# Reordered start-up constants, a rewritten pair-count prefix and earlier totals, and spread-out weight preparation in the GNN and expert-routing stage

A Trainium2 kernel in raw Bass, reviewed for correctness before it was run.

## The reference

~~~python
import numpy as np
import jax
import jax.numpy as jnp
def _softmax(x, axis=-1):
    return jax.nn.softmax(x, axis=axis)
def _gelu(x):
    return jax.nn.gelu(x, approximate=True)
def _silu(x):
    return jax.nn.silu(x)
def _sigmoid(x):
    return jax.nn.sigmoid(x)
def _layernorm(x, axis=-1, eps=1e-05):
    m = jnp.mean(x, axis=axis, keepdims=True)
    v = jnp.var(x, axis=axis, keepdims=True)
    return (x - m) / jnp.sqrt(v + eps)
def _scatter_add(tgt, idx, src, axis=0):
    return tgt.at[idx].add(src)
def _segment_sum(src, seg, n):
    return jax.ops.segment_sum(src, seg, n)
kernel_name = 'mk_adj_ffn_d1_adj_r2_2a3826'
def setup_inputs(seed: int=0):
    np.random.seed(seed)
    _w = jnp.asarray
    def _rec_inputs():
        import jax
        import jax.numpy as jnp
        _gk = jax.random.key(seed)
        x = -0.0002928 + 1 * jax.random.normal(jax.random.fold_in(_gk, 1), (64, 128, 128), jnp.float32)
        _a = jax.random.bernoulli(jax.random.fold_in(_gk, 2), 0.03125, (64, 128, 128))
        _a = jnp.logical_or(_a, jnp.swapaxes(_a, -1, -2))
        _a = jnp.logical_or(_a, jnp.eye(128, dtype=bool))
        adj = _a.astype(jnp.int32)
        return (x, adj)
    x, adj = _rec_inputs()
    def _L0_gnn_setup():
        import jax, jax.numpy as jnp
        import numpy as np
        key = jax.random.key(seed)
        k1, k2, k3, k4 = jax.random.split(key, 4)
        B, N, F, U = (8, 1024, 128, 128)
        x = jax.random.normal(k1, (B, N, F), dtype=jnp.float32)
        adj = jax.random.randint(k2, (B, N, N), 0, 2, dtype=jnp.int32)
        W_msg = jax.random.normal(k3, (F, U), dtype=jnp.float32) / np.sqrt(F)
        W_upd = jax.random.normal(k4, (F, U), dtype=jnp.float32) / np.sqrt(F)
        bias = jnp.zeros((U,), dtype=jnp.float32)
        return {'x': x, 'adj': adj, 'W_msg': W_msg, 'W_upd': W_upd, 'bias': bias}
    _L0_gnn_all = _L0_gnn_setup()
    _L0_gnn_in = {k: v for k, v in _L0_gnn_all.items() if k in ('W_msg', 'W_upd', 'bias')}
    del _L0_gnn_all
    def _L0_ffn_setup():
        import jax, jax.numpy as jnp
        import numpy as np
        TOP_K = 2
        LN_EPS = 1e-05
        key = jax.random.key(seed)
        ks = jax.random.split(key, 8)
        B, S, D, E, H = (16, 512, 128, 8, 512)
        x = jax.random.normal(ks[0], (B, S, D), dtype=jnp.float32)
        Wr = jax.random.normal(ks[1], (D, E), dtype=jnp.float32) * 0.1
        br = jnp.zeros((E,), dtype=jnp.float32)
        ln_g = jnp.ones((E, D), dtype=jnp.float32)
        ln_b = jnp.zeros((E, D), dtype=jnp.float32)
        W1 = jax.random.normal(ks[2], (E, D, H), dtype=jnp.float32) * (1.0 / np.sqrt(D))
        b1 = jnp.zeros((E, H), dtype=jnp.float32)
        W2 = jax.random.normal(ks[3], (E, H, D), dtype=jnp.float32) * (1.0 / np.sqrt(H))
        b2 = jnp.zeros((E, D), dtype=jnp.float32)
        return {'x': x, 'Wr': Wr, 'br': br, 'ln_g': ln_g, 'ln_b': ln_b, 'W1': W1, 'b1': b1, 'W2': W2, 'b2': b2}
    _L0_ffn_all = _L0_ffn_setup()
    _L0_ffn_in = {k: v for k, v in _L0_ffn_all.items() if k in ('Wr', 'br', 'ln_g', 'ln_b', 'W1', 'b1', 'W2', 'b2')}
    del _L0_ffn_all
    return {'x': x, 'adj': adj, 'L0_gnn_W_msg': _L0_gnn_in['W_msg'], 'L0_gnn_W_upd': _L0_gnn_in['W_upd'], 'L0_gnn_bias': _L0_gnn_in['bias'], 'L0_ffn_Wr': _L0_ffn_in['Wr'], 'L0_ffn_br': _L0_ffn_in['br'], 'L0_ffn_ln_g': _L0_ffn_in['ln_g'], 'L0_ffn_ln_b': _L0_ffn_in['ln_b'], 'L0_ffn_W1': _L0_ffn_in['W1'], 'L0_ffn_b1': _L0_ffn_in['b1'], 'L0_ffn_W2': _L0_ffn_in['W2'], 'L0_ffn_b2': _L0_ffn_in['b2']}
def reference(x, adj, L0_gnn_W_msg, L0_gnn_W_upd, L0_gnn_bias, L0_ffn_Wr, L0_ffn_br, L0_ffn_ln_g, L0_ffn_ln_b, L0_ffn_W1, L0_ffn_b1, L0_ffn_W2, L0_ffn_b2):
    import jax
    import jax.numpy as jnp
    def _L0_gnn_ref(x, adj, W_msg, W_upd, bias):
        import jax, jax.numpy as jnp
        import numpy as np
        a = adj.astype(x.dtype)
        h = jnp.einsum('bnf,fu->bnu', x, W_msg)
        msg_sum = jnp.einsum('bij,biu->bju', a, h)
        deg = jnp.sum(a, axis=1)
        messages = jnp.where(deg[..., None] > 0, msg_sum / jnp.maximum(deg, 1.0)[..., None], 0.0)
        out = jnp.einsum('bnf,fu->bnu', x, W_upd) + messages + bias
        return jax.nn.relu(out)
    def _L0_ffn_ref(x, Wr, br, ln_g, ln_b, W1, b1, W2, b2):
        import jax, jax.numpy as jnp
        import numpy as np
        TOP_K = 2
        LN_EPS = 1e-05
        B, S, D = x.shape
        N = B * S
        xt = x.reshape(N, D)
        logits = xt @ Wr + br
        probs = jax.nn.softmax(logits, axis=-1)
        top_p, top_idx = jax.lax.top_k(probs, TOP_K)
        weights = top_p / top_p.sum(axis=-1, keepdims=True)
        mu = xt.mean(axis=-1, keepdims=True)
        var = ((xt - mu) ** 2).mean(axis=-1, keepdims=True)
        xn = (xt - mu) * jax.lax.rsqrt(var + LN_EPS)
        xe = xn[None, :, :] * ln_g[:, None, :] + ln_b[:, None, :]
        h = jax.nn.gelu(jnp.einsum('end,edh->enh', xe, W1) + b1[:, None, :], approximate=False)
        y = jnp.einsum('enh,ehd->end', h, W2) + b2[:, None, :]
        y_tok = jnp.transpose(y, (1, 0, 2))
        sel = jnp.take_along_axis(y_tok, top_idx[:, :, None], axis=1)
        out = (weights[:, :, None] * sel).sum(axis=1)
        return out.reshape(B, S, D)
    x = x + _L0_gnn_ref(_layernorm(x, axis=-1), adj, L0_gnn_W_msg, L0_gnn_W_upd, L0_gnn_bias)
    x = x + _L0_ffn_ref(_layernorm(x, axis=-1), L0_ffn_Wr, L0_ffn_br, L0_ffn_ln_g, L0_ffn_ln_b, L0_ffn_W1, L0_ffn_b1, L0_ffn_W2, L0_ffn_b2)
    return x
_drawn_inputs = setup_inputs
def setup_inputs(seed=0):
    import zlib
    import numpy as np
    out = dict(_drawn_inputs(seed))
    spreads = {'L0_gnn_bias': (0.0, 0.1),
     'L0_ffn_br': (0.0, 0.1),
     'L0_ffn_ln_g': (1.0, 0.2),
     'L0_ffn_ln_b': (0.0, 0.1),
     'L0_ffn_b1': (0.0, 0.1),
     'L0_ffn_b2': (0.0, 0.1)}
    factors = {}
    for name, (base, spread) in spreads.items():
        noise = np.random.default_rng([zlib.crc32(name.encode()), seed]).standard_normal(out[name].shape)
        drawn = base * np.exp(spread * noise) if base else spread * noise
        out[name] = jnp.asarray(drawn.astype(out[name].dtype))
    for name, factor in factors.items():
        out[name] = (out[name] * factor).astype(out[name].dtype)
    return out
~~~

## The kernel before

This version passed the check below.

Parts that the change does not touch are left out, as marked.

~~~python
import numpy as np
import concourse.bass as bass
from concourse import mybir
from contextlib import ExitStack
F32, F16, BF16, I32 = mybir.dt.float32, mybir.dt.float16, mybir.dt.bfloat16, mybir.dt.int32
ALU = mybir.AluOpType
ACT = mybir.ActivationFunctionType
AX = mybir.AxisListType
P = 128
B, N, D = 64, 128, 128
E, H = 8, 512
C = H // P
TOKENS = B * N
EPS = 1e-5
G = 8
HG = G // 2
STEPS = B // G
PAIRS = [(a, b) for a in range(E) for b in range(a + 1, E)]
NP = len(PAIRS)
SEG = TOKENS + P
PAD_SEG = NP * SEG
TILES = TOKENS // P + NP - 1
RING = 8
MU, RS, WA, WB, TOK, ROW = D, D + 1, D + 2, D + 3, D + 4, D + 8
BIG = -3.0e38
class Done:
# ... lines 27 to 32 left out
    def wait(self, mark):
        self.engine.wait_ge(self.sem, mark)
    def rebase(self, base):
        self.base, self.n = base, 0
def moe_gnn(nc, x, adj, W_msg, W_upd, bias, Wr, br, ln_g, ln_b, W1, b1, W2, b2, out):
    ctx = ExitStack()
    with ctx:
        def sb(name, shape, dt):
            return ctx.enter_context(nc.sbuf_tensor(name, shape, dt))
        def sem(name):
            return ctx.enter_context(nc.semaphore(name))
        rows = nc.dram_tensor("rows", (PAD_SEG + P, ROW), F32, kind="Internal").ap()
# ... lines 45 to 68 left out
        w2h = [sb(f"w2h{c}", [P, E, D], F16) for c in range(C)]
        w2l = [sb(f"w2l{c}", [P, E, D], F16) for c in range(C)]
        b1c = [sb(f"b1c{c}", [P, E], F32) for c in range(C)]
        small_rows = sb("small_rows", [2 * E + E * C, P], F32)
        small_cols = sb("small_cols", [P, 2 * E + E * C], F32)
        b2row = sb("b2row", [2, E, D], F32)
        b2sc = sb("b2sc", [2, E, D], F32)
        b2hi = sb("b2hi", [2, E, D], F16)
        b2t = sb("b2t", [P, E, D], F16)
        b2hi32 = sb("b2hi32", [2, E, D], F32)
        halfsel = sb("halfsel", [2, 1], F32)
        ones2 = sb("ones2", [P, P], F16)
        b1s = sb("b1s", [P, C, E], F32)
        gsc = sb("gsc", [P, E], F32)
        amax = sb("amax", [P, 4], F32)
        amax_all = sb("amax_all", [P, 4], F32)
        amw = sb("amw", [P, E], F32)
        sc = sb("sc", [P, 16], F32)
        X = sb("X", [P, 3, G, D], F32)
        ADJ = sb("ADJ", [P, 2, G, N], I32)
        AF = sb("AF", [P, 2, G, N], F32)
        XN = sb("XN", [P, 2, G, D], F32)
        XNT = sb("XNT", [P, 2, HG * P], F32)
        UH = sb("UH", [P, G, 2 * D + 1], F32)
        T = sb("T", [P, 2, HG, D], F32)
        SR = sb("SR", [P, 4, G, ROW], F32)
        XT = sb("XT", [P, G, D], F32)
        XTT = sb("XTT", [P, 2, HG * P], F32)
# ... lines 97 to 104 left out
        ve2 = sb("ve2", [P, 2, G], F32)
        r2 = sb("r2", [P, 2, G], F32)
        dg = sb("dg", [P, 4, G], F32)
        L = sb("L", [P, 4, G, E], F32)
        rt = sb("rt", [P, 20, G], F32)
        oh = sb("oh", [P, G, NP], BF16)
        pre = sb("pre", [P, G + 1, NP], BF16)
        rk = sb("rk", [P, G, NP], F32)
        pos = sb("pos", [P, 2, G], I32)
        cntf = sb("cntf", [P, NP], F32)
        cnti = sb("cnti", [P, NP], I32)
        ntf = sb("ntf", [P, NP], F32)
        inc = sb("inc", [P, 2, NP], F32)
        tw = sb("tw", [P, 4, NP], F32)
        fld = sb("fld", [P, 4], F32)
        experts = sb("experts", [1, P, 4], I32)
        tile_row = sb("tile_row", [1, P], I32)
        fill = sb("fill", [1, NP], I32)
        R = sb("R", [P, RING, ROW], F32)
# ... lines 124 to 131 left out
        bank = [ctx.enter_context(nc.psum_tensor(f"bank{i}", [P, 512], F32)) for i in range(8)]
# ... lines 133 to 156 left out
        total_done, fld_ready, fld_row = sem("total_done"), sem("fld_ready"), sem("fld_row")
        tab_ready, fill_ready, padded = sem("tab_ready"), sem("fill_ready"), sem("padded")
        weights_ready = sem("weights_ready")
        r_in = [sem(f"r_in{i}") for i in range(RING)]
        xs_ready, xtb_done, xh_ready, xl_ready = sem("xs_ready"), sem("xtb_done"), sem("xh_ready"), sem("xl_ready")
        z_done, g_ready, h_ready, y_done = sem("z_done"), sem("g_ready"), sem("h_ready"), sem("y_done")
        o_ready = sem("o_ready")
        passed = sem("passed")
        stored = [sem(f"stored{i}") for i in range(RING)]
        block = ctx.enter_context(nc.Block())
        N_GNN_W = 7
        N_FFN_W = 6
        def wait_alone(eng, semaphore, value):
            eng.wait_ge(semaphore, value)
            eng.sem_inc(passed, 1)
        def live(j, lag, n):
            return not isinstance(j, int) or 0 <= j - lag < n
        def late(j, k):
            return not isinstance(j, int) or j - k >= 0
        def stage_a(step):
            for j in range(-2, STEPS + 2):
                step(j)
        def group(n):
            return 0 <= n < STEPS
        UH_BANK = (2, 0, 1, 2)
        def messages_of(g):
            return bank[3 + g // 3][:, g % 3 * (D + 1):(g % 3 + 1) * (D + 1)]
        B_FIRST = RING
        B_LAST = B_FIRST + (TILES - 3 - B_FIRST) // RING * RING
# ... lines 186 to 199 left out
        def pad_tails(eng, first, last):
            eng.wait_ge(fill_ready, 1)
            for p in range(first, last, 4):
                ends = nc.values_load_multi_w_load_instructions(
                    fill[0:1, p:p + 4], engines=[eng.engine], min_val=0, max_val=PAD_SEG - P,
                    skip_runtime_bounds_check_because="a segment holds all tokens and a tile more")[1]
                for at in ends:
                    eng.dma_start(rows[bass.ds(at, P), :], padrow[:, :]).then_inc(padded, 16)
        def load_experts(eng, t, n):
            return nc.values_load_multi_w_load_instructions(
# ... lines 210 to 212 left out
        def _(sp):
            for n in range(STEPS):
# ... lines 215 to 220 left out
                sp.dma_start(ADJ[:, n % 2], adj[n * G:(n + 1) * G].rearrange("g n f -> n g f"))\
                    .then_inc(adj_in[n % 2], 16)
            sp.wait_ge(consts, N_CONSTS)
            sp.dma_start(rows[PAD_SEG:PAD_SEG + P, :], padrow[:, :]).then_inc(padded, 16)
            pad_tails(sp, 0, NP // 2 // 4 * 4)
            for r in range(4):
                sp.wait_ge(scattered[r], 16 * G * len(range(r, STEPS, 4)))
            sp.wait_ge(padded, 16 * (NP + 1))
            sp.wait_ge(tab_ready, 7)
            def load_rows(t, th, q):
                if live(t, 0, TILES):
                    at = nc.values_load(tile_row[0:1, bass.ds(t, 1)], engines=[sp.engine], min_val=0, max_val=PAD_SEG,
                                        skip_runtime_bounds_check_because="a segment's row or that of the padding")
                    if late(t, RING):
                        wait_alone(sp, stored[q], 16 * th)
                    sp.dma_start(R[:, q], rows[bass.ds(at, P), :]).then_inc(r_in[q], 16)
            stage_b(sp, load_rows, TILES)
            for q in range(RING):
                sp.wait_ge(stored[q], 16 * len(range(q, TILES, RING)))
        @block.gpsimd
        def _(pool):
            n = [0]
            def const(instruction):
                instruction.then_inc(consts, 1)
                n[0] += 1
            def settle():
                pool.wait_ge(consts, n[0])
            const(pool.memset(ident[:], 0.0))
            const(pool.memset(UH[:, :, 2 * D:], 1.0))
            const(pool.memset(tri[:], 1.0))
            const(pool.memset(ones_b[:], 1.0))
            const(pool.memset(nhalf[:], -0.5))
            const(pool.memset(padrow[:], 0.0))
            const(pool.memset(pre[:], 0.0))
            const(pool.memset(SR[:], 0.0))
            const(pool.memset(b2t[:], 0.0))
            const(pool.memset(ones2[:], 0.0))
            const(pool.memset(amax[:], 0.0))
            settle()
            const(pool.affine_select(out=ident[:], in_=ident[:], compare_op=ALU.not_equal, fill=1.0, base=0,
                                     pattern=[[-1, P]], channel_multiplier=1))
            const(pool.affine_select(out=tri[:], in_=tri[:], compare_op=ALU.is_ge, fill=0.0, base=-1,
                                     pattern=[[1, P]], channel_multiplier=-1))
            const(pool.iota(rev[:], pattern=[[0, G], [-1, E]], base=E, channel_multiplier=0,
                            allow_small_or_imprecise_dtypes=True))
            off = 0
            for a in range(E - 1):
                k = E - 1 - a
                const(pool.iota(keys[:, :, off:off + k], pattern=[[0, G], [-1, k]],
                                base=E * (E - a) + E - (a + 1), channel_multiplier=0,
                                allow_small_or_imprecise_dtypes=True))
                const(pool.iota(exp_a[:, off:off + k], pattern=[[0, k]], base=a, channel_multiplier=0,
                                allow_small_or_imprecise_dtypes=True))
                const(pool.iota(exp_b[:, off:off + k], pattern=[[1, k]], base=a + 1, channel_multiplier=0,
                                allow_small_or_imprecise_dtypes=True))
                off += k
            const(pool.iota(rowb[:], pattern=[[0, G], [SEG, NP]], base=0, channel_multiplier=0,
                            allow_small_or_imprecise_dtypes=True))
            const(pool.iota(tcol[:], pattern=[[0, 1]], base=0, channel_multiplier=1,
                            allow_small_or_imprecise_dtypes=True))
            const(pool.iota(halfsel[:], pattern=[[0, 1]], base=0, channel_multiplier=1,
                            allow_small_or_imprecise_dtypes=True))
            const(pool.iota(tok[:], pattern=[[P, G]], base=0, channel_multiplier=1,
                            allow_small_or_imprecise_dtypes=True))
            const(pool.iota(padrow[:, TOK:TOK + 1].bitcast(I32), pattern=[[0, 1]], base=TOKENS,
                            channel_multiplier=0))
            assert n[0] == N_CONSTS, n[0]
            def scatter(n, graphs):
                if graphs[0] == 0:
                    pool.wait_ge(pos_ready, n + 1)
                for g in graphs:
                    pool.indirect_dma_start(rows[:, :], bass.IndirectOffsetOnAxis(ap=pos[:, n % 2, g:g + 1], axis=0),
                                            SR[:, n % 4, g, :], None).then_inc(scattered[n % 4], 16)
            def step(j):
                if group(j):
# ... lines 296 to 299 left out
                    pool.tensor_tensor(r2[:].rearrange("p a g -> p (a g)"), ve2[:].rearrange("p a g -> p (a g)"),
                                       nhalf[:], ALU.pow).then_inc(r2_ready, 1)
                    pool.wait_ge(r2_ready, 2 * j + 1)
                    pool.tensor_tensor(nm2[:, 1], nm2[:, 0], r2[:, 0], ALU.mult).then_inc(r2_ready, 1)
                if group(j - 2):
                    scatter(j - 2, range(HG))
                if group(j + 2):
                    pool.wait_ge(ve1_ready, 2 * (j + 3))
                    if j + 2 >= 1:
                        pool.wait_ge(xn_ready, G * (j + 2))
                    pool.tensor_tensor(r1[:], ve1[:], nhalf[:, 0:G], ALU.pow).then_inc(r1_ready, 1)
                    pool.wait_ge(r1_ready, 2 * (j + 2) + 1)
                    pool.tensor_tensor(nm1[:, 1], nm1[:, 0], r1[:], ALU.mult).then_inc(r1_ready, 1)
                if group(j - 2):
                    scatter(j - 2, range(HG, G))
                if j == 0:
                    pool.wait_ge(amax_in, 1)
                    pool.partition_all_reduce(amax_all[:], amax[:], P, RMAX).then_inc(amax_out, 1)
            stage_a(step)
            def normal(t, th, q):
# ... lines 320 to 324 left out
            def store(t, th, q):
                wait_alone(pool, o_ready, t + 1)
                pool.indirect_dma_start(
                    out[:, :], bass.IndirectOffsetOnAxis(ap=R[:, q, TOK:TOK + 1].bitcast(I32), axis=0),
                    o[:, q, :], None, bounds_check=TOKENS - 1, oob_is_err=False).then_inc(stored[q], 16)
            def tile(t, th, q):
                if isinstance(t, int) and t == 0:
# ... lines 332 to 336 left out
                    store(*near(t, th, q, -2))
            stage_b(pool, tile, TILES + 2)
        @block.scalar
        def _(act):
            act.dma_start(wgnn[:, 0:D], W_upd).then_inc(gnn_w, 16)
            act.dma_start(wgnn[:, D:], W_msg).then_inc(gnn_w, 16)
            for g in range(2):
                act.dma_start(bias_rows[:, g, :], bias.rearrange("(o d) -> o d", o=1).partition_broadcast(3))\
                    .then_inc(gnn_w, 16)
            act.dma_start(wr[:], Wr).then_inc(gnn_w, 16)
            act.dma_start(brb[:], br.rearrange("(o e) -> o e", o=1).partition_broadcast(P)).then_inc(gnn_w, 16)
            act.dma_start(b2row[:], b2.rearrange("(o e) d -> o e d", o=1).partition_broadcast(2)).then_inc(gnn_w, 16)
            act.dma_start(small_rows[0:E, :], ln_g).then_inc(ffn_w, 16)
            act.dma_start(small_rows[E:2 * E, :], ln_b).then_inc(ffn_w, 16)
            act.dma_start(small_rows[2 * E:, :], b1.rearrange("e (c p) -> (e c) p", p=P)).then_inc(ffn_w, 16)
            act.dma_start(w1f[:], W1.rearrange("e d h -> d e h")).then_inc(ffn_w, 16)
            for e in range(2):
                act.dma_start(w2f[:, e * 4:(e + 1) * 4], W2[e * 4:(e + 1) * 4].rearrange("e (c p) d -> p e c d", p=P))\
                    .then_inc(ffn_w, 16)
            def step(j):
                m = j + 1
                if group(m):
                    for h in range(2):
                        act.wait_ge(xnt_done, 2 * m + h + 1)
                        nc.scalar.activation(XNT[:, h], bank[h][:], ACT.Copy).then_inc(xnt_ready, 1)
                    for k in range(4):
                        act.wait_ge(uh_done, 4 * m + k + 1)
# ... lines 364 to 368 left out
                if group(j + 2):
                    n = j + 2
                    act.wait_ge(adj_in[n % 2], 16 * (n // 2 + 1))
                    if n >= 2:
                        act.wait_ge(msg_done, 3 * (n - 1))
                    nc.scalar.activation(AF[:, n % 2], ADJ[:, n % 2], ACT.Copy).then_inc(adj_f32, 1)
                if group(j):
                    act.wait_ge(r2_ready, 2 * (j + 1))
                    if j >= 1:
                        act.wait_ge(xt_done, 2 * j)
                    for g in range(G):
                        nc.scalar.activation(XT[:, g], SR[:, j % 4, g, 0:D], ACT.Identity, bias=nm2[:, 1, g:g + 1],
                                             scale=r2[:, 0, g:g + 1]).then_inc(xt_ready, 1)
                if group(j - 1):
                    act.wait_ge(gap_ready, j)
                    nc.scalar.activation(rt[:, 7], rt[:, 6], ACT.Exp).then_inc(ex_ready, 1)
                if group(j):
                    for h in range(2):
                        act.wait_ge(xt_done, 2 * j + h + 1)
                        nc.scalar.activation(XTT[:, h], bank[h][:], ACT.Copy).then_inc(xtt_ready, 1)
                if group(j + 2):
                    act.wait_ge(r1_ready, 2 * (n + 1))
                    if n >= 2:
                        act.wait_ge(xnt_done, 2 * (n - 1))
                    for g in range(G):
                        nc.scalar.activation(XN[:, n % 2, g], X[:, n % 3, g], ACT.Identity, bias=nm1[:, 1, g:g + 1],
                                             scale=r1[:, g:g + 1]).then_inc(xn_ready, 1)
                if j == 1:
                    act.wait_ge(scales_ready, 1)
                    for e in range(E):
                        nc.scalar.activation(w1f[:, e], w1f[:, e], ACT.Copy, scale=gsc[:, e:e + 1])\
                            .then_inc(w1_scaled, 1)
                    for c in range(C):
                        nc.scalar.activation(w2h[c][:], w2f[:, :, c], ACT.Copy, scale=sc[:, 4:5])\
                            .then_inc(high_ready, 1)
                    act.wait_ge(w1_scaled, E)
                    for c in range(C):
                        nc.scalar.activation(w1h[c][:], w1f[:, :, c * P:(c + 1) * P], ACT.Copy).then_inc(high_ready, 1)
            stage_a(step)
            pad_tails(act, NP // 2 // 4 * 4, NP)
            def tile(t, th, q):
                def high(t, q):
                    act.wait_ge(xtb_done, t + 1)
                    nc.scalar.activation(xh[:, q], bank[6 + q % 2][:, 0:P], ACT.Copy).then_inc(xh_ready, 1)
                def gelu(t, q, k, ex):
                    u = 2 * t + k
# ... lines 415 to 432 left out
                if live(t, 0, TILES):
                    gelu(t, q, 1, ex[1])
            stage_b(act, tile, TILES)
        @block.tensor
        def _(pe):
            mm = nc.tensor.matmul
            pe.wait_ge(consts, N_CONSTS)
            def small_columns():
                ns = 2 * E + E * C
                pe.wait_ge(ffn_w, 16 * N_FFN_W)
                nc.tensor.transpose(bank[7][:, 0:ns], small_rows[:, :], ident[0:ns, 0:ns]).then_inc(setup_pe, 1)
            def beta_products():
                pe.wait_ge(cols_ready, 1)
                for e in range(E):
                    for c in range(C):
                        mm(bank[7][:, c * E + e:c * E + e + 1], w1f[:, e, c * P:(c + 1) * P],
                           small_cols[:, E + e:E + e + 1], start=True, stop=True).then_inc(setup_pe, 1)
            def messages(m):
                if m >= 1:
                    pe.wait_ge(uh_ready, 4 * m)
                for h in range(2):
                    pe.wait_ge(xn_ready, G * m + HG * (h + 1))
                    for g in range(HG):
                        last = nc.tensor.transpose(bank[h][:, g * P:(g + 1) * P], XN[:, m % 2, h * HG + g, :], ident[:])
                    last.then_inc(xnt_done, 1)
                if m == 0:
                    pe.wait_ge(gnn_w, 16 * N_GNN_W)
                    pe.wait_ge(bias_ready, 1)
                for k in range(4):
# ... lines 462 to 469 left out
                    mm(to[:].rearrange("p (g d) -> p g d", g=2)[:, :, 0:D], ones_b[0:3, :], bias3[:], start=False,
                       stop=True).then_inc(uh_done, 1)
                pe.wait_ge(adj_f32, m + 1)
                if m >= 1:
# ... lines 474 to 479 left out
            def logits(j):
                for h in range(2):
                    pe.wait_ge(xt_ready, G * j + HG * (h + 1))
                    if h == 0:
                        pe.wait_ge(uh_ready, 4 * min(j + 2, STEPS))
                        if j == STEPS - 1:
                            pe.wait_ge(xtt_ready, 2 * j)
# ... lines 487 to 489 left out
                for h in range(2):
                    pe.wait_ge(xtt_ready, 2 * j + h + 1)
                    if j >= 1:
                        pe.wait_ge(lg_used, j)
                    for g in range(HG):
                        gg = h * HG + g
                        last = mm(bank[6][:, gg * E:(gg + 1) * E], XTT[:, h, g * P:(g + 1) * P], wr[:],
                                  start=True, stop=True)
                    last.then_inc(lg_done, 1)
            def ranks(n):
                pe.wait_ge(oh_ready, n + 1)
                if n >= 1:
                    pe.wait_ge(pos_ready, n)
                mm(bank[7][:, 0:G * NP], tri[:], oh[:].rearrange("p g n -> p (g n)"), start=True, stop=False)
                mm(bank[7][:, 0:G * NP], ones_b[:], pre[:, 0:G].rearrange("p g n -> p (g n)"), start=False,
                   stop=True).then_inc(rank_done, 1)
            def step(j):
                if group(j - 1):
                    logits(j - 1)
                if group(j - 2):
                    ranks(j - 2)
                if group(j + 1):
                    messages(j + 1)
                if j == -1:
                    small_columns()
                if j == 0:
                    beta_products()
            stage_a(step)
            pe.wait_ge(pos_ready, STEPS)
            mm(bank[7][:, 0:NP], ones_b[:], pre[:, 0], start=True, stop=True).then_inc(total_done, 1)
            pe.wait_ge(fld_ready, 1)
            for f in range(3):
                mm(bank[5][0:1, f * P:(f + 1) * P], fld[:, f:f + 1], ident[:], start=True, stop=True)\
                    .then_inc(fld_row, 1)
            pe.wait_ge(weights_ready, 1 + 2 * C)
            pe.wait_ge(tab_ready, 7)
            def turn(t, q):
                pe.wait_ge(xs_ready, t + 1)
                nc.tensor.transpose(bank[6 + q % 2][:, 0:P], xs[:, q % 2, :], ident[:]).then_inc(xtb_done, 1)
            def up(t, q, k, ex):
                z = 2 * (q % 2) + k
# ... lines 531 to 577 left out
                    turn(t + 2, (q + 2) % RING)
            stage_b(pe, tile, TILES + 2)
        @block.vector
        def _(v):
            ts, tt, stt = nc.vector.tensor_scalar, nc.vector.tensor_tensor, nc.vector.scalar_tensor_tensor
            done = Done(v, dve)
            v.wait_ge(consts, N_CONSTS)
            def bias_parts():
                for k in range(3):
                    done(ts(sel3[:, k:k + 1], tcol[0:3, :], float(k), None, ALU.is_equal))
                v.wait_ge(gnn_w, 16 * N_GNN_W)
                rest = bias_rows
                for k in range(3):
                    m = done(nc.vector.tensor_copy(bias_part[:, k], rest[:]))
                    done.wait(m)
# ... lines 593 to 599 left out
                done.wait(m)
                stt(bias3[:], bias_part[:, 2], sel3[:, 2:3], bias3[:], ALU.mult, ALU.add).then_inc(bias_ready, 1)
            def columns():
                v.wait_ge(setup_pe, 1)
                nc.vector.tensor_copy(small_cols[:], bank[7][:, 0:2 * E + E * C]).then_inc(cols_ready, 1)
            def scales():
                v.wait_ge(ffn_w, 16 * N_FFN_W)
                v.wait_ge(gnn_w, 16 * N_GNN_W)
                m = done(nc.vector.tensor_reduce(amw[:], w1f[:], AX.X, ALU.max, apply_absolute_value=True))
                done(nc.vector.tensor_reduce(amax[:, 1:2], w2f[:].rearrange("p e c d -> p (e c d)"), AX.X, ALU.max,
                                             apply_absolute_value=True))
                done(nc.vector.tensor_reduce(amax[0:2, 3:4], b2row[:].rearrange("p e d -> p (e d)"), AX.X, ALU.max,
                                             apply_absolute_value=True))
                done.wait(m)
                v.wait_ge(cols_ready, 1)
                m = done(tt(amw[:], amw[:], small_cols[:, 0:E], ALU.mult))
                v.wait_ge(setup_pe, 1 + E * C)
                mb = done(tt(b1s[:], bank[7][:, 0:E * C].rearrange("p (c e) -> p c e", c=C),
                             small_cols[:, 2 * E:].rearrange("p (e c) -> p c e", c=C), ALU.add))
                done.wait(mb)
                for c in range(C):
# ... lines 621 to 642 left out
                done(ts(sc[:, 4:5], sc[:, 13:14], 2.0 ** 9, None, ALU.mult))
                done(ts(sc[:, 5:6], sc[:, 14:15], 2.0 ** 14, None, ALU.mult))
                m = done(tt(sc[:, 6:7], sc[:, 10:11], sc[:, 11:12], ALU.mult))
                done.wait(m)
                done(ts(sc[:, 6:7], sc[:, 6:7], 2.0 ** -23, None, ALU.mult))
                ts(gsc[:], small_cols[:, 0:E], sc[:, 3:4], None, ALU.mult).then_inc(scales_ready, 1)
                done(ts(b2sc[:], b2row[:], sc[0:2, 4:5], None, ALU.mult))
                m = done(ts(ones2[0:2, :], ident[0:2, :], 0.0, sc[0:2, 5:6], ALU.mult, ALU.add))
                done.wait(m)
                m = done(nc.vector.tensor_copy(b2hi[:], b2sc[:]))
                done.wait(m)
                m = done(tt(b2hi32[:], b2sc[:], b2hi[:], ALU.subtract))
                done.wait(m)
                m = done(tt(b2hi32[:], b2hi32[:], b2hi[:], ALU.subtract))
                done.wait(m)
                stt(b2t[0:2].rearrange("p e d -> p (e d)"), b2hi32[:].rearrange("p e d -> p (e d)"), halfsel[:, 0:1],
                    b2hi[:].rearrange("p e d -> p (e d)"), ALU.mult, ALU.add)\
                    .then_inc(weights_ready, 1)
            def low_halves(c):
                v.wait_ge(high_ready, C + c + 1)
                tt(w1l[c][:], w1f[:, :, c * P:(c + 1) * P], w1h[c][:], ALU.subtract).then_inc(weights_ready, 1)
                stt(w2l[c][:], w2f[:, :, c], sc[:, 4:5], w2h[c][:], ALU.mult, ALU.subtract)\
                    .then_inc(weights_ready, 1)
# ... lines 666 to 670 left out
            class Statistics:
                def __init__(self, rows_of, st, mv):
                    self.rows_of, self.st, self.mv, self.marks = rows_of, st, mv, []
                def one(self):
                    k = len(self.marks)
                    if k < G:
# ... lines 677 to 684 left out
            def residual(j):
# ... lines 686 to 698 left out
                for g in range(G):
                    stt(T[:, g // HG, g % HG], messages_of(g)[:, 0:D], dg[:, 2, g:g + 1], UH[:, g, 0:D],
                        ALU.mult, ALU.add).then_inc(msg_used, 1)
                if j >= 4:
                    v.wait_ge(scattered[j % 4], 16 * G * (j // 4))
                for h in range(2):
                    v.wait_ge(msg_used, HG * (2 * j + h + 1))
                    stt(SR[:, j % 4, h * HG:(h + 1) * HG, 0:D], T[:, h], 0.0, X[:, j % 3, h * HG:(h + 1) * HG],
                        ALU.max, ALU.add).then_inc(x2_ready, 1)
                v.wait_ge(x2_ready, 2 * (j + 1))
            def places(n, stats):
                v.wait_ge(ex_ready, n + 1)
                m = done(ts(den, ex, 1.0, None, ALU.add))
                stats.one()
                v.wait_ge(rank_done, n + 1)
                done(nc.vector.tensor_copy(pre[:, 0], pre[:, G]))
                mr = done(tt(rk[:], bank[7][:, 0:G * NP].rearrange("p (g n) -> p g n", g=G), rowb[:], ALU.add))
                done.wait(m)
                m = done(nc.vector.reciprocal(w1_, den))
                stats.one()
                done.wait(mr)
                mr = done(tt(rk[:], rk[:], oh[:], ALU.mult))
                done.wait(m)
                m = done(ts(w1_, w1_, sc[:, 6:7], None, ALU.mult))
                stats.one()
                done.wait(m)
                m = done(tt(w2_, ex, w1_, ALU.mult))
                stats.one()
                done.wait(m)
                m = done(tt(dw, w2_, w1_, ALU.subtract))
# ... lines 729 to 740 left out
                with nc.allow_low_precision(reason="sums of whole numbers below 2**24"):
                    nc.vector.tensor_reduce(pos[:, n % 2], rk[:], AX.X, ALU.add).then_inc(pos_ready, 1)
            def route(n, stats):
                v.wait_ge(lg_done, 2 * (n + 1))
                tt(l, bank[6][:, 0:G * E].rearrange("p (g e) -> p g e", g=G),
                   brb[:].unsqueeze(1).to_broadcast(shape), ALU.add).then_inc(lg_used, 1)
                stats.one()
                v.wait_ge(lg_used, n + 1)
                m = done(nc.vector.tensor_reduce(m1, l, AX.X, ALU.max))
                stats.one()
# ... lines 751 to 778 left out
                done.wait(m)
                done(tt(lo, k1, k2, ALU.min))
                m = done(tt(hi, k1, k2, ALU.max))
                done(tt(sw, k2, k1, ALU.is_gt))
                done.wait(m)
                m = done(stt(key, hi, float(E), lo, ALU.mult, ALU.add))
                stats.one()
                done.wait(m)
                m = done(tt(oh[:], keys[:], key.unsqueeze(2).to_broadcast([P, G, NP]), ALU.is_equal))
                stats.one()
                done.wait(m)
                for g in range(G):
                    i_ = tt(pre[:, g + 1], pre[:, g], oh[:, g], ALU.add)
                    if g < G - 1:
                        m = done(i_)
                        stats.one()
                        done.wait(m)
                    else:
                        i_.then_inc(oh_ready, 1)
            class Nothing:
                def one(self):
                    pass
            def step(j):
                stats2 = stats1 = Nothing()
                if group(j):
                    residual(j)
                    stats2 = Statistics(lambda g: SR[:, j % 4, g, 0:D], st2, mv2)
                if group(j - 2):
                    places(j - 2, stats2)
                if group(j):
                    m = stats2.rest()
                    if j >= 1:
                        v.wait_ge(r2_ready, 2 * j)
                    done.wait(m)
                    ts(ve2[:, 0], mv2[:, :, 1], EPS, None, ALU.add).then_inc(ve2_ready, 1)
                    ts(nm2[:, 0], mv2[:, :, 0], -1.0, None, ALU.mult).then_inc(ve2_ready, 1)
                    v.wait_ge(ve2_ready, 3 * j + 1)
                    stt(ve2[:, 1], ve2[:, 0], EPS, mv2[:, :, 1], ALU.mult, ALU.add).then_inc(ve2_ready, 1)
                if group(j + 2):
                    n = j + 2
# ... lines 819 to 822 left out
                if group(j + 2):
                    m = stats1.rest()
                    if n >= 1:
                        v.wait_ge(r1_ready, 2 * n)
                    done.wait(m)
                    ts(ve1[:], mv1[:, :, 1], EPS, None, ALU.add).then_inc(ve1_ready, 1)
                    ts(nm1[:, 0], mv1[:, :, 0], -1.0, None, ALU.mult).then_inc(ve1_ready, 1)
                if group(j):
                    done(nc.vector.tensor_copy(SR[:, j % 4, :, MU], mv2[:, :, 0]))
                    v.wait_ge(r2_ready, 2 * (j + 1))
                    nc.vector.tensor_copy(SR[:, j % 4, :, RS], r2[:, 1]).then_inc(r2_used, 1)
                if j == -2:
                    bias_parts()
                if j == -1:
                    columns()
                if j == 0:
                    scales()
                if 2 <= j < 2 + C:
                    low_halves(j - 2)
            stage_a(step)
            v.wait_ge(pos_ready, STEPS)
            done(nc.vector.memset(fld[:, 3:4], 0.0))
            v.wait_ge(total_done, 1)
            done(nc.vector.tensor_copy(cntf[:], bank[7][:, 0:NP]))
            m = done(ts(cnti[:], bank[7][:, 0:NP], float(P - 1), None, ALU.add))
            done.wait(m)
            tt(fill[:], cntf[0:1], rowb[0:1, 0], ALU.add).then_inc(fill_ready, 1)
            m = done(ts(cnti[:], cnti[:], 7, None, ALU.logical_shift_right))
            done.wait(m)
            m = done(nc.vector.tensor_copy(ntf[:], cnti[:]))
            done.wait(m)
            m = done(nc.vector.tensor_copy(inc[:, 0], ntf[:]))
            done.wait(m)
            a, s = 0, 1
            while s < NP:
                done(tt(inc[:, 1 - a, s:], inc[:, a, s:], inc[:, a, :NP - s], ALU.add))
                m = done(nc.vector.tensor_copy(inc[:, 1 - a, :s], inc[:, a, :s]))
# ... lines 860 to 877 left out
            done.wait(m)
            done(nc.vector.tensor_reduce(fld[:, 0:1], tw[:, 0], AX.X, ALU.add))
            done(nc.vector.tensor_reduce(fld[:, 1:2], tw[:, 2], AX.X, ALU.add))
            m = done(nc.vector.tensor_reduce(fld[:, 2:3], tw[:, 3], AX.X, ALU.add))
            done.wait(m)
            ts(fld[:, 2:3], fld[:, 2:3], float(PAD_SEG), None, ALU.add).then_inc(fld_ready, 1)
            v.wait_ge(fld_row, 3)
            for k in range(2):
                nc.vector.tensor_copy(experts[:, :, k], bank[5][0:1, k * P:(k + 1) * P]).then_inc(tab_ready, 1)
                back = 1 if k == 0 else 2
                nc.vector.tensor_copy(experts[:, back:, 3 - k], bank[5][0:1, k * P:(k + 1) * P - back])\
                    .then_inc(tab_ready, 1)
            nc.vector.memset(experts[:, 0, 3:4], 0).then_inc(tab_ready, 1)
# ... lines 891 to 911 left out
            def tile(t, th, q):
# ... lines 913 to 924 left out
                if live(t, 0, TILES):
                    low_half(t, q, 0)
                    high_half(t, q, 1)
                    low_half(t, q, 1)
            b0 = [done.base + done.n, 0]
            def rebase_b(i):
                done.rebase(b0[0] + RING * i - 2)
            stage_b(v, tile, TILES + 2, rebase_b)
N_CONSTS = 11 + 3 + 3 * (E - 1) + 5
RMAX = bass.bass_isa.ReduceOp.max
_INS = ["x", "adj", "L0_gnn_W_msg", "L0_gnn_W_upd", "L0_gnn_bias", "L0_ffn_Wr", "L0_ffn_br", "L0_ffn_ln_g",
        "L0_ffn_ln_b", "L0_ffn_W1", "L0_ffn_b1", "L0_ffn_W2", "L0_ffn_b2"]
def kernel(**inputs):
    import numpy as _np
    import concourse.bacc as _bacc
    from concourse.bass_utils import run_bass_kernel_spmd as _run
    nc = _bacc.Bacc("TRN2", target_bir_lowering=False, num_devices=1)
    arrays, args = {}, []
    for name in _INS:
        a = _np.ascontiguousarray(inputs[name])
        arrays[f"in_{name}"] = a
        args.append(nc.dram_tensor(f"in_{name}", a.shape, mybir.dt.from_np(a.dtype), kind="ExternalInput").ap())
    out = nc.dram_tensor("out_rows", (TOKENS, D), F32, kind="ExternalOutput").ap()
# ... lines 948 to 951 left out
~~~

## The change

The change shortens the critical path at both ends of the first stage. A small set of constants is made first, so that the first graphs can start while the pool engine makes the rest. The per-graph running sums in `pre` are replaced by TensorE accumulation over `oh` plus a per-partition `carry`, and the pair totals are taken as soon as the last routing is known. Weight scaling, low halves and the `b2` rows are spread over later steps or moved behind the tile table, and the `b2` maximum is taken from an eight-partition copy.

~~~diff
--- before.py
+++ after.py
@@ -71,8 +71,9 @@
         b1c = [sb(f"b1c{c}", [P, E], F32) for c in range(C)]
         small_rows = sb("small_rows", [2 * E + E * C, P], F32)
         small_cols = sb("small_cols", [P, 2 * E + E * C], F32)
         b2row = sb("b2row", [2, E, D], F32)
+        b2s = sb("b2s", [E, D], F32)
         b2sc = sb("b2sc", [2, E, D], F32)
         b2hi = sb("b2hi", [2, E, D], F16)
         b2t = sb("b2t", [P, E, D], F16)
         b2hi32 = sb("b2hi32", [2, E, D], F32)
@@ -107,9 +108,10 @@
         dg = sb("dg", [P, 4, G], F32)
         L = sb("L", [P, 4, G, E], F32)
         rt = sb("rt", [P, 20, G], F32)
         oh = sb("oh", [P, G, NP], BF16)
-        pre = sb("pre", [P, G + 1, NP], BF16)
+        carry = sb("carry", [P, NP], BF16)
+        csum = sb("csum", [P, NP], BF16)
         rk = sb("rk", [P, G, NP], F32)
         pos = sb("pos", [P, 2, G], I32)
         cntf = sb("cntf", [P, NP], F32)
         cnti = sb("cnti", [P, NP], I32)
@@ -163,9 +165,9 @@
         o_ready = sem("o_ready")
         passed = sem("passed")
         stored = [sem(f"stored{i}") for i in range(RING)]
         block = ctx.enter_context(nc.Block())
-        N_GNN_W = 7
+        N_GNN_W = 8
         N_FFN_W = 6
         def wait_alone(eng, semaphore, value):
             eng.wait_ge(semaphore, value)
             eng.sem_inc(passed, 1)
@@ -245,21 +247,33 @@
                 n[0] += 1
             def settle():
                 pool.wait_ge(consts, n[0])
             const(pool.memset(ident[:], 0.0))
+            const(pool.memset(nhalf[:], -0.5))
+            const(pool.iota(tcol[:], pattern=[[0, 1]], base=0, channel_multiplier=1,
+                            allow_small_or_imprecise_dtypes=True))
+            const(pool.memset(ones_b[:], 1.0))
             const(pool.memset(UH[:, :, 2 * D:], 1.0))
+            settle()
+            const(pool.affine_select(out=ident[:], in_=ident[:], compare_op=ALU.not_equal, fill=1.0, base=0,
+                                     pattern=[[-1, P]], channel_multiplier=1))
+            assert n[0] == N_EARLY, n[0]
+            def deviations(n):
+                pool.wait_ge(ve1_ready, 2 * (n + 1))
+                if n >= 1:
+                    pool.wait_ge(xn_ready, G * n)
+                pool.tensor_tensor(r1[:], ve1[:], nhalf[:, 0:G], ALU.pow).then_inc(r1_ready, 1)
+                pool.wait_ge(r1_ready, 2 * n + 1)
+                pool.tensor_tensor(nm1[:, 1], nm1[:, 0], r1[:], ALU.mult).then_inc(r1_ready, 1)
+            deviations(0)
             const(pool.memset(tri[:], 1.0))
-            const(pool.memset(ones_b[:], 1.0))
-            const(pool.memset(nhalf[:], -0.5))
             const(pool.memset(padrow[:], 0.0))
-            const(pool.memset(pre[:], 0.0))
-            const(pool.memset(SR[:], 0.0))
+            const(pool.memset(carry[:], 0.0))
+            const(pool.memset(SR[:, :, :, D:], 0.0))
             const(pool.memset(b2t[:], 0.0))
             const(pool.memset(ones2[:], 0.0))
             const(pool.memset(amax[:], 0.0))
             settle()
-            const(pool.affine_select(out=ident[:], in_=ident[:], compare_op=ALU.not_equal, fill=1.0, base=0,
-                                     pattern=[[-1, P]], channel_multiplier=1))
             const(pool.affine_select(out=tri[:], in_=tri[:], compare_op=ALU.is_ge, fill=0.0, base=-1,
                                      pattern=[[1, P]], channel_multiplier=-1))
             const(pool.iota(rev[:], pattern=[[0, G], [-1, E]], base=E, channel_multiplier=0,
                             allow_small_or_imprecise_dtypes=True))
@@ -274,10 +288,8 @@
                 const(pool.iota(exp_b[:, off:off + k], pattern=[[1, k]], base=a + 1, channel_multiplier=0,
                                 allow_small_or_imprecise_dtypes=True))
                 off += k
             const(pool.iota(rowb[:], pattern=[[0, G], [SEG, NP]], base=0, channel_multiplier=0,
-                            allow_small_or_imprecise_dtypes=True))
-            const(pool.iota(tcol[:], pattern=[[0, 1]], base=0, channel_multiplier=1,
                             allow_small_or_imprecise_dtypes=True))
             const(pool.iota(halfsel[:], pattern=[[0, 1]], base=0, channel_multiplier=1,
                             allow_small_or_imprecise_dtypes=True))
             const(pool.iota(tok[:], pattern=[[P, G]], base=0, channel_multiplier=1,
@@ -302,15 +314,10 @@
                     pool.wait_ge(r2_ready, 2 * j + 1)
                     pool.tensor_tensor(nm2[:, 1], nm2[:, 0], r2[:, 0], ALU.mult).then_inc(r2_ready, 1)
                 if group(j - 2):
                     scatter(j - 2, range(HG))
-                if group(j + 2):
-                    pool.wait_ge(ve1_ready, 2 * (j + 3))
-                    if j + 2 >= 1:
-                        pool.wait_ge(xn_ready, G * (j + 2))
-                    pool.tensor_tensor(r1[:], ve1[:], nhalf[:, 0:G], ALU.pow).then_inc(r1_ready, 1)
-                    pool.wait_ge(r1_ready, 2 * (j + 2) + 1)
-                    pool.tensor_tensor(nm1[:, 1], nm1[:, 0], r1[:], ALU.mult).then_inc(r1_ready, 1)
+                if group(j + 2) and j + 2 > 0:
+                    deviations(j + 2)
                 if group(j - 2):
                     scatter(j - 2, range(HG, G))
                 if j == 0:
                     pool.wait_ge(amax_in, 1)
@@ -339,8 +346,9 @@
         @block.scalar
         def _(act):
             act.dma_start(wgnn[:, 0:D], W_upd).then_inc(gnn_w, 16)
             act.dma_start(wgnn[:, D:], W_msg).then_inc(gnn_w, 16)
+            act.dma_start(b2s[:], b2).then_inc(gnn_w, 16)
             for g in range(2):
                 act.dma_start(bias_rows[:, g, :], bias.rearrange("(o d) -> o d", o=1).partition_broadcast(3))\
                     .then_inc(gnn_w, 16)
             act.dma_start(wr[:], Wr).then_inc(gnn_w, 16)
@@ -392,18 +400,20 @@
                         act.wait_ge(xnt_done, 2 * (n - 1))
                     for g in range(G):
                         nc.scalar.activation(XN[:, n % 2, g], X[:, n % 3, g], ACT.Identity, bias=nm1[:, 1, g:g + 1],
                                              scale=r1[:, g:g + 1]).then_inc(xn_ready, 1)
-                if j == 1:
-                    act.wait_ge(scales_ready, 1)
-                    for e in range(E):
-                        nc.scalar.activation(w1f[:, e], w1f[:, e], ACT.Copy, scale=gsc[:, e:e + 1])\
+                for k in range(3 * (j - 1), min(3 * j, E + 2 * C)) if j >= 1 else ():
+                    c = k % C
+                    if k == 0:
+                        act.wait_ge(scales_ready, 1)
+                    if k < E:
+                        nc.scalar.activation(w1f[:, k], w1f[:, k], ACT.Copy, scale=gsc[:, k:k + 1])\
                             .then_inc(w1_scaled, 1)
-                    for c in range(C):
+                    elif k < E + C:
                         nc.scalar.activation(w2h[c][:], w2f[:, :, c], ACT.Copy, scale=sc[:, 4:5])\
                             .then_inc(high_ready, 1)
-                    act.wait_ge(w1_scaled, E)
-                    for c in range(C):
+                    else:
+                        act.wait_ge(w1_scaled, E)
                         nc.scalar.activation(w1h[c][:], w1f[:, :, c * P:(c + 1) * P], ACT.Copy).then_inc(high_ready, 1)
             stage_a(step)
             pad_tails(act, NP // 2 // 4 * 4, NP)
             def tile(t, th, q):
@@ -435,9 +445,9 @@
             stage_b(act, tile, TILES)
         @block.tensor
         def _(pe):
             mm = nc.tensor.matmul
-            pe.wait_ge(consts, N_CONSTS)
+            pe.wait_ge(consts, N_EARLY)
             def small_columns():
                 ns = 2 * E + E * C
                 pe.wait_ge(ffn_w, 16 * N_FFN_W)
                 nc.tensor.transpose(bank[7][:, 0:ns], small_rows[:, :], ident[0:ns, 0:ns]).then_inc(setup_pe, 1)
@@ -500,24 +510,35 @@
                 pe.wait_ge(oh_ready, n + 1)
                 if n >= 1:
                     pe.wait_ge(pos_ready, n)
                 mm(bank[7][:, 0:G * NP], tri[:], oh[:].rearrange("p g n -> p (g n)"), start=True, stop=False)
-                mm(bank[7][:, 0:G * NP], ones_b[:], pre[:, 0:G].rearrange("p g n -> p (g n)"), start=False,
-                   stop=True).then_inc(rank_done, 1)
+                for k in range(1, G):
+                    mm(bank[7][:, k * NP:G * NP], ones_b[:], oh[:, 0:G - k].rearrange("p g n -> p (g n)"),
+                       start=False, stop=False)
+                mm(bank[7][:, 0:G * NP].rearrange("p (g n) -> p g n", g=G), ones_b[:],
+                   carry[:].unsqueeze(1).to_broadcast([P, G, NP]), start=False, stop=True).then_inc(rank_done, 1)
+            def totals():
+                pe.wait_ge(oh_ready, STEPS)
+                pe.wait_ge(lg_used, STEPS)
+                for g in range(G):
+                    mm(bank[6][:, 0:NP], ones_b[:], oh[:, g], start=(g == 0), stop=False)
+                mm(bank[6][:, 0:NP], ones_b[:], carry[:], start=False, stop=True).then_inc(total_done, 1)
             def step(j):
+                if j == STEPS:
+                    ranks(j - 2)
                 if group(j - 1):
                     logits(j - 1)
-                if group(j - 2):
+                if j == STEPS + 1:
+                    totals()
+                if group(j - 2) and j != STEPS:
                     ranks(j - 2)
                 if group(j + 1):
                     messages(j + 1)
                 if j == -1:
                     small_columns()
                 if j == 0:
                     beta_products()
             stage_a(step)
-            pe.wait_ge(pos_ready, STEPS)
-            mm(bank[7][:, 0:NP], ones_b[:], pre[:, 0], start=True, stop=True).then_inc(total_done, 1)
             pe.wait_ge(fld_ready, 1)
             for f in range(3):
                 mm(bank[5][0:1, f * P:(f + 1) * P], fld[:, f:f + 1], ident[:], start=True, stop=True)\
                     .then_inc(fld_row, 1)
@@ -580,10 +601,10 @@
         @block.vector
         def _(v):
             ts, tt, stt = nc.vector.tensor_scalar, nc.vector.tensor_tensor, nc.vector.scalar_tensor_tensor
             done = Done(v, dve)
-            v.wait_ge(consts, N_CONSTS)
             def bias_parts():
+                v.wait_ge(consts, N_EARLY)
                 for k in range(3):
                     done(ts(sel3[:, k:k + 1], tcol[0:3, :], float(k), None, ALU.is_equal))
                 v.wait_ge(gnn_w, 16 * N_GNN_W)
                 rest = bias_rows
@@ -607,10 +628,9 @@
                 v.wait_ge(gnn_w, 16 * N_GNN_W)
                 m = done(nc.vector.tensor_reduce(amw[:], w1f[:], AX.X, ALU.max, apply_absolute_value=True))
                 done(nc.vector.tensor_reduce(amax[:, 1:2], w2f[:].rearrange("p e c d -> p (e c d)"), AX.X, ALU.max,
                                              apply_absolute_value=True))
-                done(nc.vector.tensor_reduce(amax[0:2, 3:4], b2row[:].rearrange("p e d -> p (e d)"), AX.X, ALU.max,
-                                             apply_absolute_value=True))
+                done(nc.vector.tensor_reduce(amax[0:E, 3:4], b2s[:], AX.X, ALU.max, apply_absolute_value=True))
                 done.wait(m)
                 v.wait_ge(cols_ready, 1)
                 m = done(tt(amw[:], amw[:], small_cols[:, 0:E], ALU.mult))
                 v.wait_ge(setup_pe, 1 + E * C)
@@ -645,8 +665,9 @@
                 m = done(tt(sc[:, 6:7], sc[:, 10:11], sc[:, 11:12], ALU.mult))
                 done.wait(m)
                 done(ts(sc[:, 6:7], sc[:, 6:7], 2.0 ** -23, None, ALU.mult))
                 ts(gsc[:], small_cols[:, 0:E], sc[:, 3:4], None, ALU.mult).then_inc(scales_ready, 1)
+            def b2_rows():
                 done(ts(b2sc[:], b2row[:], sc[0:2, 4:5], None, ALU.mult))
                 m = done(ts(ones2[0:2, :], ident[0:2, :], 0.0, sc[0:2, 5:6], ALU.mult, ALU.add))
                 done.wait(m)
                 m = done(nc.vector.tensor_copy(b2hi[:], b2sc[:]))
@@ -710,13 +731,16 @@
                 v.wait_ge(ex_ready, n + 1)
                 m = done(ts(den, ex, 1.0, None, ALU.add))
                 stats.one()
                 v.wait_ge(rank_done, n + 1)
-                done(nc.vector.tensor_copy(pre[:, 0], pre[:, G]))
+                with nc.allow_low_precision(reason="whole numbers of at most 256"):
+                    mc = done(nc.vector.tensor_reduce(csum[:], oh[:].rearrange("p g n -> p n g"), AX.X, ALU.add))
                 mr = done(tt(rk[:], bank[7][:, 0:G * NP].rearrange("p (g n) -> p g n", g=G), rowb[:], ALU.add))
                 done.wait(m)
                 m = done(nc.vector.reciprocal(w1_, den))
                 stats.one()
+                done.wait(mc)
+                done(tt(carry[:], carry[:], csum[:], ALU.add))
                 done.wait(mr)
                 mr = done(tt(rk[:], rk[:], oh[:], ALU.mult))
                 done.wait(m)
                 m = done(ts(w1_, w1_, sc[:, 6:7], None, ALU.mult))
@@ -783,27 +807,25 @@
                 done.wait(m)
                 m = done(stt(key, hi, float(E), lo, ALU.mult, ALU.add))
                 stats.one()
                 done.wait(m)
-                m = done(tt(oh[:], keys[:], key.unsqueeze(2).to_broadcast([P, G, NP]), ALU.is_equal))
-                stats.one()
-                done.wait(m)
-                for g in range(G):
-                    i_ = tt(pre[:, g + 1], pre[:, g], oh[:, g], ALU.add)
-                    if g < G - 1:
-                        m = done(i_)
-                        stats.one()
-                        done.wait(m)
-                    else:
-                        i_.then_inc(oh_ready, 1)
+                tt(oh[:], keys[:], key.unsqueeze(2).to_broadcast([P, G, NP]), ALU.is_equal).then_inc(oh_ready, 1)
+            def tails():
+                v.wait_ge(total_done, 1)
+                m = done(nc.vector.tensor_copy(cntf[:], bank[6][:, 0:NP]))
+                done(ts(cnti[:], bank[6][:, 0:NP], float(P - 1), None, ALU.add))
+                done.wait(m)
+                tt(fill[:], cntf[0:1], rowb[0:1, 0], ALU.add).then_inc(fill_ready, 1)
             class Nothing:
                 def one(self):
                     pass
             def step(j):
                 stats2 = stats1 = Nothing()
                 if group(j):
                     residual(j)
                     stats2 = Statistics(lambda g: SR[:, j % 4, g, 0:D], st2, mv2)
+                if j == STEPS + 1:
+                    tails()
                 if group(j - 2):
                     places(j - 2, stats2)
                 if group(j):
                     m = stats2.rest()
@@ -833,21 +855,16 @@
                     nc.vector.tensor_copy(SR[:, j % 4, :, RS], r2[:, 1]).then_inc(r2_used, 1)
                 if j == -2:
                     bias_parts()
                 if j == -1:
+                    v.wait_ge(consts, N_CONSTS)
                     columns()
                 if j == 0:
                     scales()
-                if 2 <= j < 2 + C:
-                    low_halves(j - 2)
+                if STEPS - 2 <= j <= STEPS:
+                    low_halves(j - STEPS + 2)
             stage_a(step)
-            v.wait_ge(pos_ready, STEPS)
             done(nc.vector.memset(fld[:, 3:4], 0.0))
-            v.wait_ge(total_done, 1)
-            done(nc.vector.tensor_copy(cntf[:], bank[7][:, 0:NP]))
-            m = done(ts(cnti[:], bank[7][:, 0:NP], float(P - 1), None, ALU.add))
-            done.wait(m)
-            tt(fill[:], cntf[0:1], rowb[0:1, 0], ALU.add).then_inc(fill_ready, 1)
             m = done(ts(cnti[:], cnti[:], 7, None, ALU.logical_shift_right))
             done.wait(m)
             m = done(nc.vector.tensor_copy(ntf[:], cnti[:]))
             done.wait(m)
@@ -880,8 +897,10 @@
             done(nc.vector.tensor_reduce(fld[:, 1:2], tw[:, 2], AX.X, ALU.add))
             m = done(nc.vector.tensor_reduce(fld[:, 2:3], tw[:, 3], AX.X, ALU.add))
             done.wait(m)
             ts(fld[:, 2:3], fld[:, 2:3], float(PAD_SEG), None, ALU.add).then_inc(fld_ready, 1)
+            b2_rows()
+            low_halves(C - 1)
             v.wait_ge(fld_row, 3)
             for k in range(2):
                 nc.vector.tensor_copy(experts[:, :, k], bank[5][0:1, k * P:(k + 1) * P]).then_inc(tab_ready, 1)
                 back = 1 if k == 0 else 2
@@ -930,8 +949,9 @@
             def rebase_b(i):
                 done.rebase(b0[0] + RING * i - 2)
             stage_b(v, tile, TILES + 2, rebase_b)
 N_CONSTS = 11 + 3 + 3 * (E - 1) + 5
+N_EARLY = 6
 RMAX = bass.bass_isa.ReduceOp.max
 _INS = ["x", "adj", "L0_gnn_W_msg", "L0_gnn_W_upd", "L0_gnn_bias", "L0_ffn_Wr", "L0_ffn_br", "L0_ffn_ln_g",
         "L0_ffn_ln_b", "L0_ffn_W1", "L0_ffn_b1", "L0_ffn_W2", "L0_ffn_b2"]
 def kernel(**inputs):
~~~

## The check

The check is the build for the chip, then a run in the instruction-level simulator with its race detector on. The run must end, and the outputs must be finite and agree with the reference within bounds. The ways it can end:

A. it passes
B. a data race: two accesses to the same memory (SBUF, PSUM or DRAM) that nothing orders, a PSUM bank conflict among them
C. a semaphore race: a wait that different increments can meet, or an increment or clear that is not ordered with a wait and can change what the wait sees
D. deadlock or hang: instructions wait on each other for ever, whether the build finds the cycle, the simulator stops, or the run times out
E. NaN or inf turns up in an output or on the way
F. wrong values: finite, but they differ from the reference by more than the check allows
G. a read of memory that was never written or still holds another tile's data, or an access out of bounds
H. the build refuses the kernel: no space, an operand or instruction that the hardware rules do not allow, or a check of the builder such as low-precision accumulation
I. the chip stops the program with an error

## The review, before the run

**Constants.** Six increments come before `assert n[0] == N_EARLY`: `ident`, `nhalf`, `tcol`, `ones_b`, `UH`, then the `affine_select` on `ident` after `settle()`. Seven memsets bring the count to 13. `tri`, `rev`, 21 iotas and four more make 40, which equals `N_CONSTS`. All increments come from one in-order engine, so 6 means the finished `ident`.

PE waits only for `N_EARLY`, but early on it uses just `ident`, `ones_b` and the ones column of `UH`. `tri` and `carry` are late constants. Their first PE use is in `ranks(0)`, behind `oh_ready`. Vector raises that at step 1, after `v.wait_ge(consts, N_CONSTS)` at step -1, so the order holds transitively.

Before that wait, the shown Vector code computes only X statistics and `bias_parts`, which needs the early `tcol`. SR columns 0:D are no longer cleared, but `residual` writes them before any read.

**Start-up cycle.** `deviations(0)` needs `ve1_ready >= 2`. Vector gives that at step -2 before any wait on `consts`. Vector's step -1 then needs `r1_ready >= 2`, which `deviations(0)` provides. No cycle remains. `deviations(n)` keeps the old thresholds with n = j + 2.

**Prefix.** The k-th matmul adds `oh[:, 0:G - k]` into columns from `k * NP`, so graph g receives graphs 0..g-1. The last matmul adds the broadcast `carry` over all 224 columns. Only the first has `start=True`, and it covers the whole range, so its written-bits let every later matmul add. Per-partition counts reach at most 64, exact in bf16. The `csum` reduction stands inside `allow_low_precision`.

**`carry` and `oh`.**
- Vector updates `carry` in `places(n)` after `rank_done >= n + 1`, so PE has read the old value.
- `ranks(n + 1)` waits for `pos_ready >= n + 1`, raised after the update.
- `done.wait(mc)` orders `csum` before `carry`.
- The `oh` write no longer uses `done`, but Vector rereads `oh` only after `rank_done`, which follows `oh_ready`.
- `route(n + 1)` runs after `places(n)`, so PE has finished with the old `oh`.

**Totals (least trusted place).** PE step 9 runs `totals()` before `ranks(7)`. `oh_ready >= 8` implies `places(6)` has run, so `carry` holds groups 0..6 and `oh` holds group 7. `places(7)` cannot update `carry` early, because it needs `rank_done >= 8`, which PE raises after `totals`.

Bank 6 is free because `pe.wait_ge(lg_used, STEPS)` covers the last logits read. `tails()` reads bank 6 long before stage B writes it, with `weights_ready` and `tab_ready` between. `cnti` has no wait of its own in `tails()`, but `places(7)` waits on later `dve` marks before the shift.

`fill_ready` now fires earlier. Padding was already unordered with the last scatter and starts at each count, so the rows are disjoint.

**Step 8 order.** `ranks(6)` before `logits(7)` needs only `oh_ready >= 7` and `pos_ready >= 6`, both from Vector step 7.

**Weights.** ACT runs k = 0..15 over j = 1..6, three per step: eight scalings, four `w2h`, four `w1h`. `low_halves(0..2)` at j = 6..8 needs `high_ready` 5, 6, 7, reached in ACT step 5. The last needs 8, reached in step 6. `weights_ready` gets 1 + 2·4 = 9, as PE expects. `b2_rows` follows `fld_ready` and precedes Vector's wait for `fld_row`; PE issues those rows before it waits for weights, so nothing closes a loop.

**DMA counts and shapes.** `gnn_w` receives eight DMAs and `N_GNN_W` is 8. `b2s` is [8, 128], and its maximum equals that of the duplicated `b2row`; the other `amax` rows are zero. SBUF grows by about 120 bytes per partition.

**Remaining doubt.** The zero-step moving operand `carry[:].unsqueeze(1).to_broadcast(...)` is a new matmul form here. Its shape matches the output, and the three-dimensional `bias3` matmul output is a near precedent. The sections left out are the other uncertainty.

A 86%, B 4%, C 2%, D 2%, E 1%, F 2%, G 1%, H 2%, I 0%

Forecast: A

## The result

The version passed the check.

## Why

The version passed the build and the simulator with its race detector on. The slips below are reasoning from the code and were not run.

**Start-up.** Pool makes six constants, then runs `deviations(0)`, which waits on `ve1_ready`. Vector produces that in its step -2, before `bias_parts` asks for `N_EARLY`. Its full wait, `v.wait_ge(consts, N_CONSTS)`, now stands in step -1. Had that wait stayed at the top of the Vector block, Vector would want 40 while Pool had given at most 6 and was itself waiting for Vector: a deadlock.

Six increments mean the finished `ident`: `settle()` holds Pool until the first five are in, and the sixth belongs to the `affine_select`. PE may therefore start at `N_EARLY`. The late `tri` and `carry` reach PE only behind `oh_ready`, which Vector raises after its full wait. The total is 6 + 7 + 27 = 40.

**Accumulation.** The `tri` matmul covers `bank[7][:, 0:G * NP]` with `start=True`. All later ones use `start=False` inside that range, so they add. Per the Trainium skill's PSUM page, a first matmul clears the written-bits of the whole 2 KiB bank in its quadrants. On the chip, a `start=True` on a matmul of the `k` loop would have made a later matmul overwrite the columns before `k * NP`, giving wrong ranks.

**`carry`.** PE reads it in `ranks(n)`. Vector updates it only after `v.wait_ge(rank_done, n + 1)`. The update finishes before `pos_ready`, because a later wait is on the mark of `w1_`, issued after it. The next `ranks` waits for `pos_ready`. `done.wait(mc)` separates the write of `csum` from its read. Without it, that same-engine read would be unordered. Each partition sees 64 tokens, so `carry` stays at or below 64 and is exact in BF16.

**Totals.** PE calls `totals()` before `ranks(7)` in step 9. `oh_ready` at 8 means `places(6)` is past, so `carry` holds groups 0 to 6 and `oh` group 7. `places(7)` cannot change `carry` until `rank_done` is 8, which comes after `totals`. Vector's step 9 also runs `tails()`, which waits for `total_done`, before `places(7)`, so the update would be held back even in the opposite order on PE. Without either hold, group 7 could be counted twice.

**Bank 6.** The logits are finished with when `oh_ready` is 8, and `pe.wait_ge(lg_used, STEPS)` says so explicitly. Stage B writes the bank only after `tab_ready`, which Vector raises after `tails()`.

**Weights.** ACT works through k = 0 to 15 in steps 1 to 6. `low_halves` asks for `high_ready` 5, 6, 7 in steps 6 to 8 and 8 afterwards. All are supplied in ACT steps 5 and 6, and no ACT line shown waits for `weights_ready`. `c = k % C` picks the right chunk because `E` is a multiple of `C`. `weights_ready` reaches 1 + 2·4 = 9.

**DMA counts.** Eight DMAs increment `gnn_w`, and `N_GNN_W` is 8. Left at 7, the wait could pass with one or more of the eight transfers unfinished.

**Not settled.** The call of `route` stands in lines left out; its place after `places` in each step follows from the surrounding lines and the outcome. Nothing shown measures whether the change made the kernel faster.

## On a chip

No chip run is shown, so the speed and the behaviour of the zero-step moving operand `carry[:].unsqueeze(1).to_broadcast([P, G, NP])` on silicon stay open; no page or run shown measures that form on a chip. From the code, stale written-bits from an earlier kernel should not matter to the new matmul groups, since each opens with `start=True` over its whole range.

## The review in hindsight

The forecast of A was right. The deciding step was the totals argument: `places(7)` cannot update `carry` early "because it needs `rank_done >= 8`, which PE raises after `totals`". That settled both the race question and the double count with one pair of lines. The wait for `total_done` in `tails()`, which Vector runs before `places(7)`, holds the update back as well; the review did not cite it. The start-up cycle was closed equally well, by placing `ve1_ready` before any Vector wait on `consts`.

Bank 6 is rightly credited to `lg_used`; `oh_ready >= 8` already implies it. For `carry`, the later wait on the mark of `w1_`, which the review did not cite, also shows the update complete before `pos_ready`. This does not change the outcome.

## What to carry to other kernels

When constants are split into an early and a late set, list for each engine the first use of every late one and find the chain that orders it. Then look for an engine that makes constants while waiting on an engine that waits for them.
When a running sum is replaced by a carry plus partial products, check at each reader which groups are in the carry and which wait keeps the next update away.
A PSUM group built from several matmuls should open with one start, because a later start clears the written-bits of the bank in the quadrants it writes.
A Vector result read by the next Vector instruction needs a wait between the two that covers its completion: the Trainium skill's page "VectorE: DVE Perf Modes" reports stale reads on trn2 without one.
